# A change to a kernel

A Trainium2 kernel in raw Bass. Each change is traced through the code before it is run; then its result is given, and at the end why.

## The inputs

From the reference program:

~~~python
kernel_name = 'mk_decoder_preln_d1_seqx_r8_7954e2'
~~~

The reference program's inputs, by name, type and shape:

~~~text
x: float32 [32, 64, 128]
ctx_1024: float32 [32, 64, 128]
mask_Bx1xS2_bk0: bool [32, 1, 64]
L0_attn_wq: float32 [8, 128, 64]
L0_attn_wk: float32 [8, 128, 64]
L0_attn_wv: float32 [8, 128, 64]
L0_attn_wo: float32 [8, 64, 128]
L0_attn_w_lr: float32 [128, 2]
L0_attn_w_target: float32 [128, 128]
L0_attn_w_gates: float32 [128, 8]
L0_attn_rms_w: float32 [128]
L0_xattn_W_out: float32 [128, 128]
L0_xattn_scale: float32 []
L0_xattn_log_C: float32 []
L0_ffn_ln_gamma: float32 [128]
L0_ffn_ln_beta: float32 [128]
L0_ffn_router_w: float32 [8, 128]
L0_ffn_gate_up_w: float32 [8, 512, 128]
L0_ffn_down_w: float32 [8, 128, 256]
~~~

## The kernel

This version passes the check below. Parts that the changes do not touch are left out, as marked.

~~~python
from contextlib import ExitStack
import concourse.bass as bass
import numpy as np
from concourse import mybir
ALU = mybir.AluOpType
ACT = mybir.ActivationFunctionType
F32 = mybir.dt.float32
BF16 = mybir.dt.bfloat16
I32 = mybir.dt.int32
U8 = mybir.dt.uint8
AX_X = mybir.AxisListType.X
P = 128
BATCH, S, D = 32, 64, 128
TOK = BATCH * S
NT = TOK // P
H, DH = 8, 64
# ... lines 17 to 22 stand in the diff
ROW = 132
CAP = TOK + P
JOBS = TOPK * TOK // P + E - 1
SPARE = JOBS - TOPK * TOK // P
PARTS = 4
PART = NT // PARTS
SLOTS = E * CAP + SPARE * P
NOWHERE = 1 << 20
LN_EPS = 1e-5
RMS_EPS = float(np.finfo(np.float32).eps)
ROUTER_EPS = 1e-8
CLAMP = 10000.0
# ... lines 35 to 52 stand in the diff
    c[:, C_EDGE:C_EDGE + NT] = np.arange(NT) * P
    c[:, C_TRI:C_TRI + E * E] = np.tril(np.ones((E, E))).ravel()
    c[:, C_HALF:C_SIDE] = -0.5
    c[:, C_SIDE:] = (np.arange(P)[:, None] // S) == np.arange(2)
    b = np.zeros((P, 3 * P + S), np.float32)
    b[:, 0:P] = np.eye(P)
    b[:, P:2 * P] = np.triu(np.ones((P, P)), 1)
    b[:, 2 * P:3 * P] = 1.0
    b[:, 3 * P:] = np.where(np.arange(S) > np.arange(P)[:, None] % S, FAR, 0.0)
    row = np.zeros((P, NT, TOPK), np.int32)
    row[:] = np.arange(P)[:, None, None] + P * np.arange(NT)[:, None] + TOK * np.arange(TOPK)
    tail = np.zeros((P, ROW), np.float32)
    tail[:, 130] = np.full(P, NOWHERE, np.int32).view(np.float32)
    return c, b, row, tail
def decoder_layer(nc, x, ctx, ctxT, mask, wq, wk, wv, wo, small, woutT, guT, downT, consts,
                  bconsts, rows, tail, out):
    slots = nc.dram_tensor("slots", (SLOTS, ROW), F32, kind="Internal").ap()
    results = nc.dram_tensor("results", (TOPK * TOK, D), F32, kind="Internal").ap()
    with ExitStack() as stack:
        def sb(name, shape, dt=F32):
            return stack.enter_context(nc.sbuf_tensor(name, shape, dt))
        def sem(name):
            return stack.enter_context(nc.semaphore(name))
        cst = sb("cst", [P, C_ALL])
# ... lines 77 to 89 left out
        guT_sb = sb("guT_sb", [P, E, 2 * F])
        downT_sb = sb("downT_sb", [P, E, 2, D])
        rows_sb = sb("rows_sb", [P, NT, TOPK], I32)
        tail_sb = sb("tail_sb", [P, ROW])
        mask_sb = sb("mask_sb", [P, NT], U8)
# ... lines 95 to 101 stand in the diff
        ones_b = bcst[:, 2 * P:3 * P]
        causal_b = bcst[:, 3 * P:3 * P + S]
        warm = sb("warm", [P, 512], BF16)
        x_all = sb("x_all", [P, NT, D])
        res_all = sb("res_all", [P, NT, D])
# ... lines 107 to 118 stand in the diff
        kbd = two("kbd", [P, NJ, 2, 2, S])
        v_sb = two("v_sb", [P, 2, NJ, DH])
        egate = two("egate", [P, H])
        rowmax = two("rowmax", [P, H])
        probs = two("probs", [P, H, S])
        den = two("den", [P, H])
        fac = two("fac", [P, H])
        pT_sb = sb("pT_sb", [P, NJ, P])
        oT_sb = sb("oT_sb", [P, NJ, P])
        x1_sb = two("x1_sb", [P, D])
        stat1 = sb("stat1", [P, 6])
        mv1 = two("mv1", [P, 2])
# ... lines 131 to 137 stand in the diff
        rden = sb("rden", [P, HH, 2])
        a_sb = two("a_sb", [P, 2, HH, XD])
        aT_sb = two("aT_sb", [64, 2, 2, S])
        x2_sb = two("x2_sb", [P, D])
        stat2 = sb("stat2", [P, 6])
        mv2 = two("mv2", [P, 2])
        var2 = two("var2", [P, 2])
# ... lines 145 to 151 stand in the diff
        elog = sb("elog", [P, 2, E])
        esum = sb("esum", [P, 2])
# ... lines 154 to 158 left out
        top = sb("top", [P, 2, TOPK])
        largest = sb("largest", [P, TOPK, 2, E])
        first = sb("first", [P, TOPK, 2, E])
        pick = sb("pick", [P, TOPK, 2])
        onehot = sb("onehot", [P, 2, TOPK, E])
        both_b = sb("both_b", [P, 2, E], BF16)
        total_b = sb("total_b", [P, 2, E], BF16)
# ... lines 166 to 172 stand in the diff
        k_ps = bank[1][:, :].rearrange("p (j b k) -> p j b k", j=NJ, b=2)
        v_ps = bank[2][:, :].rearrange("p (b j e) -> p b j e", b=2, j=NJ)
# ... lines 175 to 178 left out
        b5 = bank[5]
        logit_ps = b5[:, 384:384 + E]
        rank_ps = b5[:, 256:256 + 2 * E].rearrange("p (t e) -> p t e", t=2)
        ca_ps = wide[:, 0:HH * 2 * XC].rearrange("p (h b c) -> p h b c", h=HH, b=2)
        l_x0, l_x = sem("l_x0"), sem("l_x")
        warm_ready = sem("warm_ready")
# ... lines 185 to 192 stand in the diff
        a_stat, a_mean, a_var, a_rstd, t_ready = (
            sem("a_stat"), sem("a_mean"), sem("a_var"), sem("a_rstd"), sem("t_ready"))
# ... lines 195 to 202 left out
        p_turned, pT_ready, o_done, oT_ready, wo_done = (
            sem("p_turned"), sem("pT_ready"), sem("o_done"), sem("oT_ready"), sem("wo_done"))
# ... lines 205 to 210 stand in the diff
        ca_done, rden_ready, a_ready, a_turned, aT_ready, x2_done = (
            sem("ca_done"), sem("rden_ready"), sem("a_ready"), sem("a_turned"), sem("aT_ready"),
# ... lines 213 to 219 left out
        picked = [sem(f"picked{n}") for n in range(PICK_STEPS)]
        both_ready, rank_done, place_ready, at_place, slot_sum, slot_ready = (
# ... lines 222 to 228 stand in the diff
            sem("count_done"), sem("table_step"), sem("table_done"), sem("table_ready"))
        tails_done = sem("tails_done")
# ... lines 231 to 239 left out
        g_sb = [sb(f"g_sb{k}", [P, ROW]) for k in range(RING)]
# ... lines 241 to 251 left out
        over = sb("over", [P, E, NT])
# ... lines 253 to 259 left out
        table = sb("table", [1, 2 * P], I32)
        tail_row = sb("tail_row", [1, E], I32)
        y_all = sb("y_all", [P, TOPK, NT, D])
        def after(eng, semaphore, tile):
            if isinstance(tile, int) and tile < 0:
                return
# ... lines 266 to 286 stand in the diff
                    tail_row[0:1, e:e + 1], engines=[kind], min_val=0, max_val=SLOTS - P,
                    skip_runtime_bounds_check_because="e * CAP + a count of at most TOK")
                eng.dma_start(slots[bass.ds(r, P), :], tail_sb[:, :]).then_inc(tails_done, 16)
        def load_results(eng, choice):
            for k in range(RING):
                eng.wait_ge(y_out[k], 16 * len(range(k, JOBS, RING)))
            y_v = results.rearrange("(c t p) d -> p c t d", p=P, c=TOPK)
            for n in range(PARTS):
                eng.dma_start(y_all[:, choice, n * PART:(n + 1) * PART, :],
# ... lines 296 to 298 left out
        def _(sp):
            x_v = x.rearrange("(t p) d -> p t d", p=P)
            sp.dma_start(x_all[:, 0:2, :], x_v[:, 0:2, :]).then_inc(l_x0, 16)
            sp.dma_start(small_sb[:, :], small).then_inc(l_small, 16)
# ... lines 303 to 331 stand in the diff
                after(sp, jtanh_ready, j - RING)
                after(sp, g_turned, j - RING)
                settle(sp)
                r = nc.values_load(
                    table[0:1, bass.ds(j, 1)], engines=[mybir.EngineType.SP], min_val=0,
                    max_val=SLOTS - P,
                    skip_runtime_bounds_check_because="a job of an expert starts within its "
                    "region, and of the others there are at most SPARE")
                sp.dma_start(g_sb[k][:, :], slots[bass.ds(r, P), :]).then_inc(l_job[k], 16)
            for j in range(RING):
                load_job(j, j)
            with sp.Fori(1, JOBS // RING) as lot:
# ... lines 344 to 349 left out
            for n in range(PARTS):
                sp.wait_ge(sum_step, 2 * n + 2)
                sp.dma_start(o_v[:, n * PART:(n + 1) * PART, :],
                             res_all[:, n * PART:(n + 1) * PART, :]).then_inc(stored, 16)
            sp.wait_ge(stored, 16 * PARTS)
        @block.tensor
        def _(pe):
            def mm(o, l, r, start=True, stop=True, **kw):
                return pe.matmul(o, lhsT=l, rhs=r, start=start, stop=stop, **kw)
            def turn_t(t, p):
                after(pe, t_ready, t)
                after(pe, egate_ready, t - 1)
                pe.transpose(tr_ps[:, 0:P], t_sb[p], ident).then_inc(t_turned, 1)
# ... lines 363 to 377 left out
            def gates(t, p):
                after(pe, aT_ready, t - 3)
                mm(gate_ps, tT_sb[p], wgate_sb[:, :]).then_inc(gate_done, 1)
# ... lines 381 to 398 left out
            def attend(t, p):
                after(pe, pT_ready, t)
                settle(pe)
                for j in range(NJ):
                    for b in range(2):
                        for r in range(2):
                            rows = slice(r * 64, r * 64 + 64)
                            ins = mm(oT_ps[rows, j, b * S:(b + 1) * S], v_sb[p][rows, b, j, :],
                                     pT_sb[rows, j, b * S:(b + 1) * S])
                ins.then_inc(o_done, 1)
            def project_o(t, p):
                after(pe, oT_ready, t)
                after(pe, shifted, last(t + 1))
                for j in range(NJ):
                    ins = mm(bank[3][:, 0:D], oT_sb[:, j, :], wo_sb[:, j, :],
                             start=(j == 0), stop=(j == NJ - 1))
                ins.then_inc(wo_done, 1)
            def turn_xq(t, p):
# ... lines 417 to 435 stand in the diff
                for h in range(XH):
                    ins = mm(wide[(h % 2) * 64:(h % 2) * 64 + 64,
# ... lines 438 to 440 left out
            def turn_a(t, p):
                after(pe, a_ready, t)
                if isinstance(t, int) and t == 0:
                    after(pe, tT_ready, t + 3)
                after(pe, xnT_ready, t - 1)
                settle(pe)
# ... lines 447 to 469 left out
            def route(t, p):
# ... lines 471 to 473 left out
                mm(logit_ps, xnT_sb[p], routerT_sb[:, :]).then_inc(logit_done, 1)
# ... lines 475 to 486 left out
            free_bank = wide[:, 512:1024]
            pe.wait_ge(warm_ready, 1)
            keep_warm(9, free_bank)
            def step(i, p):
                q = 1 - p
                drain = isinstance(i, int) and NT <= i < NT + 2
                if isinstance(i, int) and i < 0:
                    pe.wait_ge(l_c, 16)
                if isinstance(i, int) and i == 0:
                    keep_warm(8, free_bank)
                    pe.wait_ge(l_qk, 32)
                    pe.wait_ge(l_v, 16)
# ... lines 499 to 505 stand in the diff
                if has(i, 4):
                    route(i - 4, p)
# ... lines 508 to 515 left out
                if drain:
                    keep_warm(4 if i == NT else 7, bank[2][:, :])
# ... lines 518 to 521 left out
                if isinstance(i, int) and 0 <= i < 2:
                    keep_warm(5, free_bank)
                if drain:
                    keep_warm(3 if i == NT else 6, bank[2][:, :])
                if has(i, 2):
# ... lines 527 to 532 stand in the diff
                    project_v(i, p)
                if has(i, -1):
                    turn_t(i + 1, q)
                if drain:
                    keep_warm(3 if i == NT else 9, bank[2][:, :])
# ... lines 538 to 540 left out
                    turn_xn(i - 3, q)
                if has(i, 1):
# ... lines 543 to 549 stand in the diff
            mm(rank_ps[:, 0], ones_b, total_b[:, 1], start=False).then_inc(count_done, 1)
            pe.wait_ge(table_step, TABLE_STEPS)
            for c in range(2):
                ins = mm(bank[3][0:1, c * P:(c + 1) * P], jval[:, c:c + 1], ident)
# ... lines 554 to 556 left out
            pe.wait_ge(l_gu, 16)
            pe.wait_ge(l_down, 16)
            def turn_g(j, k, lot):
                after(pe, gT_ready, j - 1)
                pe.wait_ge(l_job[k], lot * 16 + 16)
                pe.transpose(gT_ps, g_sb[k][:, 0:D], ident).then_inc(g_turned, 1)
            def gate_up(j, k, e):
                if not job(j, -1):
                    after(pe, gT_ready, j)
                mm(gu_ps[k % 3][:, :], gT_sb[k % 3][:, :], at(guT_sb, e)).then_inc(gu_done, 1)
# ... lines 567 to 602 left out
        def _(act):
            for dst, src, done in ((cst, consts, l_c), (wk_sb, wk, l_qk),
                                   (wo_sb, wo, l_out), (woutT_sb, woutT, l_out),
                                   (mask_sb, mask, l_mask), (rows_sb, rows, l_rows)):
                act.dma_start(dst[:], src).then_inc(done, 16)
# ... lines 608 to 656 left out
            def step(i, p):
                q = 1 - p
                if isinstance(i, int) and i < 0:
                    act.wait_ge(l_small, 16)
                if isinstance(i, int) and i == 0:
                    nc.scalar.activation(xscale[:, 1:2], scal[:, 1:2], ACT.Exp).then_inc(xscale_ready, 1)
                    act.wait_ge(kbd_zeroed, 1)
                if has(i, 0):
                    evacuate_q(i, p)
                if has(i, 3):
                    turn_a(i - 3, q)
                if has(i, 0):
                    evacuate_k(i, p)
                if has(i, 4):
                    router_exp(i - 4, p)
                if has(i, 1):
                    turn_p(i - 1)
                if has(i, 0):
                    gates(i, p)
                if isinstance(i, int) and i == 2:
                    act.wait_ge(xscale_ready, 2)
                if has(i, 2):
                    cross_tanh(i - 2, p)
                    cross_exp(i - 2, p)
                if has(i, 0):
                    softmax(i, p)
                if has(i, 1):
                    turn_o(i - 1)
                if has(i, -1):
                    turn_t(i + 1, q)
                if has(i, 0):
# ... lines 688 to 694 stand in the diff
                nc.scalar.activation(jtanh[k][:, :], gu_ps[k][:, 0:F], ACT.Tanh,
# ... lines 696 to 706 left out
            def job_step(i, k, lot):
# ... lines 708 to 716 left out
        def _(dve):
            def aggregate(mv, st, st_ready, mv_ready, t):
# ... lines 719 to 740 stand in the diff
                nc.vector.tensor_copy(kbd[p][0:64, :, :, 0], k_ps[0:64]).then_inc(k0_ready, 1)
# ... lines 742 to 744 left out
            def shift(t, p):
                after(dve, max_ready, t)
                after(dve, p_turned, t - 2)
                nc.vector.tensor_tensor(probs[p], s_ps, rowmax[p].unsqueeze(2).broadcast_to([P, H, S]),
                                        ALU.subtract).then_inc(shifted, 1)
            def sum_probs(t, p):
                after(dve, probs_ready, t)
                nc.vector.tensor_reduce(den[p], probs[p], AX_X, ALU.add).then_inc(den_ready, 1)
            def factor(t, p):
                after(dve, den_ready, t)
                after(dve, egate_ready, t)
                nc.vector.scalar_tensor_tensor(out=den[p], in0=egate[p], scalar=1.0, in1=den[p],
                                               op0=ALU.add, op1=ALU.mult).then_inc(fac_sum, 1)
# ... lines 758 to 760 left out
            def weigh(t, p):
                after(dve, fac_ready, t)
                nc.vector.tensor_tensor(probs[p], probs[p], fac[p].unsqueeze(2).broadcast_to([P, H, S]),
                                        ALU.mult).then_inc(weighed, 1)
            def residual1(t, p):
                after(dve, wo_done, t)
                nc.vector.tensor_tensor(x1_sb[p], bank[3][:, 0:D], at(x_all, t),
                                        ALU.add).then_inc(x1_ready, 1)
            def take_x1_stats(t, p):
                after(dve, x1_ready, t)
                nc.vector.bn_stats(stat1[:, :], x1_sb[p]).then_inc(x1_stat, 1)
            def take_x1_mean(t, p):
                aggregate(mv1[p], stat1[:, :], x1_stat, x1_mean, t)
            def x1_variance(t, p):
                after(dve, x1_mean, t)
                nc.vector.tensor_scalar(var1[p], mv1[p][:, 1:2], LN_EPS, None,
                                        ALU.add).then_inc(x1_var, 1)
            def cross_query(t, p):
                after(dve, x1_rstd, t)
                after(dve, xq_turned, t - 2)
                nc.vector.tensor_scalar(xq_sb[p], x1_sb[p], mv1[p][:, 0:1], rstd1[p][:, 0:1],
                                        ALU.subtract, ALU.mult).then_inc(xq_ready, 1)
            def spread_query(t, p):
# ... lines 784 to 791 stand in the diff
                nc.vector.reciprocal(rden[:, :, :], ca_ps[:, :, :, XD]).then_inc(rden_ready, 1)
            def cross_weigh(t, p):
                after(dve, rden_ready, t)
                after(dve, a_turned, t - 2)
                for b in range(2):
                    ins = nc.vector.tensor_tensor(
                        a_sb[p][:, b], ca_ps[:, :, b, 0:XD],
                        rden[:, :, b:b + 1].broadcast_to([P, HH, XD]), ALU.mult)
                ins.then_inc(a_ready, 1)
            def residual2(t, p):
                after(dve, x2_done, t)
                after(dve, res_ready, t - 2)
                nc.vector.tensor_tensor(x2_sb[p], b5[:, 0:D], x1_sb[p], ALU.add).then_inc(x2_ready, 1)
            def take_x2_stats(t, p):
                after(dve, x2_ready, t)
                nc.vector.bn_stats(stat2[:, :], x2_sb[p]).then_inc(x2_stat, 1)
            def take_x2_mean(t, p):
                aggregate(mv2[p], stat2[:, :], x2_stat, x2_mean, t)
            def x2_variance(t, p):
                after(dve, x2_mean, t)
                nc.vector.tensor_scalar(var2[p][:, 0:1], mv2[p][:, 1:2], LN_EPS, None, ALU.add)
                nc.vector.tensor_scalar(var2[p][:, 1:2], mv2[p][:, 1:2], 1.0 + LN_EPS,
                                        LN_EPS * LN_EPS, ALU.mult, ALU.add).then_inc(x2_var, 1)
            def norm_x(t, p):
# ... lines 816 to 818 left out
                nc.vector.tensor_scalar(xn_sb[p], x2_sb[p], mv2[p][:, 0:1], rstd2[p][:, 1:2],
                                        ALU.subtract, ALU.mult).then_inc(xn_ready, 1)
            def norm_xhat(t, p):
                nc.vector.tensor_scalar(xhat[p], x2_sb[p], mv2[p][:, 0:1], rstd2[p][:, 0:1],
                                        ALU.subtract, ALU.mult).then_inc(xhat_ready, 1)
# ... lines 824 to 832 left out
            def choose(t, n):
# ... lines 834 to 851 left out
                elif n > 0:
# ... lines 853 to 856 left out
                    elif m == 1:
                        ins = nc.vector.tensor_tensor(
                            largest[:, k], pr[:, :, :],
                            top[:, :, k].unsqueeze(2).broadcast_to([P, 2, E]), ALU.is_ge)
                    elif m == 2:
                        ins = nc.vector.tensor_tensor(first[:, k], largest[:, k], rev2, ALU.mult)
                    elif m == 3:
                        ins = nc.vector.tensor_reduce(pick[:, k], first[:, k], AX_X, ALU.max)
                    else:
                        ins = nc.vector.tensor_tensor(
                            onehot[:, :, k], rev2, pick[:, k].unsqueeze(2).broadcast_to([P, 2, E]),
                            ALU.is_equal)
                ins.then_inc(picked[n], 2)
            def chosen(t):
                after(dve, picked[PICK_STEPS - 1], t + 1)
# ... lines 872 to 884 stand in the diff
                    nc.vector.tensor_tensor(
                        place[:, :, :], rank_ps,
                        cst[:, C_BASE:C_BASE + E].unsqueeze(1).broadcast_to([P, 2, E]),
                        ALU.add).then_inc(place_ready, 2)
                    after(dve, both_ready, t + 1)
                    nc.vector.tensor_tensor(total_b[:, :, :], total_b[:, :, :], both_b[:, :, :],
                                            ALU.add).then_inc(total_ready, 2)
                elif n == 1:
                    after(dve, place_ready, t + 1)
                    for k in range(TOPK):
                        ins = nc.vector.tensor_tensor(scratch[:, :, k], onehot[:, :, k],
                                                      place[:, :, :], ALU.mult)
                    ins.then_inc(at_place, 2)
                elif n == 2:
                    after(dve, at_place, t + 1)
                    nc.vector.tensor_reduce(slot_f[:, :, :], scratch[:, :, :, :], AX_X,
# ... lines 901 to 907 stand in the diff
                ins = nc.vector.memset(kbd[p].rearrange("p j b a k -> p (j b a k)"), 0.0)
            ins.then_inc(kbd_zeroed, 1)
            def step(i, p):
                q = 1 - p
                if isinstance(i, int) and i == 0:
# ... lines 913 to 916 left out
                    nc.vector.tensor_scalar(xscale[:, 0:1], scal[:, 0:1], float(1 / np.sqrt(XD)),
                                            None, ALU.mult).then_inc(xscale_ready, 1)
                if isinstance(i, int) and i == 1:
                    dve.wait_ge(l_c, 16)
                    dve.wait_ge(l_mask, 16)
                    nc.vector.tensor_scalar(valid[:, :], mask_sb[:, :], -1.0, 1.0, ALU.mult,
                                            ALU.add).then_inc(valid_ready, 1)
                    dve.wait_ge(valid_ready, 1)
                    nc.vector.tensor_tensor(
                        side_ok[:, :, :], valid[:, :].unsqueeze(2).broadcast_to([P, NT, 2]),
# ... lines 927 to 933 stand in the diff
                    if pair:
                        for n in steps:
                            choose(i - 5, n)
                def to_slots(n):
                    if n == 0:
                        if pair:
                            place_rows(i - 5, n)
                    elif p == 0 and has(i, 5):
# ... lines 942 to 959 stand in the diff
                    max_logit(i - 4, p)
# ... lines 961 to 1010 left out
                if pair:
# ... lines 1012 to 1015 left out
                if has(i, 1):
# ... lines 1017 to 1023 stand in the diff
            def chain(ins):
# ... lines 1025 to 1028 left out
            lane = cst[:, C_LANE:C_LANE + 1]
            chain(nc.vector.tensor_copy(counts[:, :], b5[:, 256:256 + E]))
            nc.vector.tensor_tensor(tail_row[:, :], counts[0:1, :], cst[0:1, C_BASE:C_BASE + E],
                                    ALU.add).then_inc(tail_row_ready, 1)
            chain(nc.vector.tensor_tensor(
                over[:, :, :], counts[:, :].unsqueeze(2).broadcast_to([P, E, NT]),
# ... lines 1035 to 1053 left out
            def gate(j, k):
                after(dve, jtanh_ready, j)
                nc.vector.scalar_tensor_tensor(out=jtanh[k][:, :], in0=jtanh[k][:, :], scalar=1.0,
                                               in1=gu_ps[k][:, 0:F], op0=ALU.add,
                                               op1=ALU.mult).then_inc(gated, 1)
                after(dve, gated, j)
                after(dve, h_turned, j - 3)
                nc.vector.tensor_tensor(hid[k][:, :], jtanh[k][:, :], gu_ps[k][:, F:2 * F],
                                        ALU.mult).then_inc(hid_ready, 1)
# ... lines 1063 to 1065 left out
            def scale(j, k, lot):
                after(dve, y_done, j)
                after(dve, meta_ready, j)
                if not (isinstance(j, int) and j < RING):
                    dve.wait_ge(y_out[k], lot * 16)
                nc.vector.tensor_scalar(y_sb[k][:, :], y_ps[k % 2], meta[k][:, 0:1], None,
                                        ALU.mult).then_inc(y_ready, 1)
            def job_step(i, k, lot):
                if job(i, 0):
                    if not (isinstance(i, int) and i < RING):
                        dve.wait_ge(y_out[k], lot * 16)
                    keep_meta(i, k)
                    gate(i, k % 3)
                if job(i, 2):
                    scale(i - 2, (k - 2) % RING, lot - (1 if k < 2 else 0))
            jobs_loop(dve, job_step)
            for n in range(PARTS):
                dve.wait_ge(l_y[n], 32)
                r = res_all[:, n * PART:(n + 1) * PART, :]
                for c in range(TOPK):
                    if c > 0:
                        dve.wait_ge(sum_step, 2 * n + c)
                    nc.vector.tensor_tensor(r, r, y_all[:, c, n * PART:(n + 1) * PART, :],
                                            ALU.add).then_inc(sum_step, 1)
        @block.gpsimd
# ... lines 1091 to 1140 stand in the diff
                    nc.gpsimd.tensor_tensor(at(res_all, i - 3), x2_sb[q], xhat[q],
# ... lines 1142 to 1161 stand in the diff
                    after(pool, y_ready, i - 2)
                    settle(pool)
                    nc.gpsimd.indirect_dma_start(
                        results, bass.IndirectOffsetOnAxis(meta[kk][:, 1:2].bitcast(I32), 0),
# ... lines 1166 to 1174 stand in the diff
    for i in range(-1, RING):
        step(i, i % RING, i // RING)
    with eng.Fori(1, (JOBS - 1) // RING) as lot:
        for k in range(RING):
            step(lot * RING + k, k, lot)
    for i in range((JOBS - 1) // RING * RING, JOBS + 2):
        step(i, i % RING, i // RING)
def kernel(**inputs):
    import concourse.bacc as bacc
    from concourse.bass_utils import run_bass_kernel_spmd
    a = {k: np.asarray(v) for k, v in inputs.items()}
    c, b, row, tail = constants()
    ctx = a["ctx_1024"].reshape(TOK, D)
# ... lines 1188 to 1219 left out
~~~

## The check

Each version is built for the chip and then run in the instruction-level simulator with its race detector on. The run must end, and the outputs must be finite and agree with the reference within bounds. A version can fail by a data race, a semaphore race, a deadlock, NaN or inf, wrong values, a read of memory that it has not written, or a refusal by the build. The simulator fills memory that was never written with NaN and refuses most reads of bytes that still belong to an earlier tile. The race detector takes semaphore waits and drains, with what follows from them, as order. Queue order serves between TensorE's matmuls and transposes, except in the row-tile case below; on another engine it does not order a compute instruction's write after an earlier compute instruction's read, whatever the distance. It also counts as data races, when nothing orders them, two engines on one PSUM bank and 32-partition quadrant, reads included; two matmuls from different row tiles of one tiling mode into one bank and quadrant; and two Pool instructions in which different Q7 cores both read or both write the same 16 partitions, the cores being counted from each operand's start partition. A wait on an engine's compute instruction covers its earlier compute instructions. Most reads of SBUF or PSUM bytes last written under another tensor's name are refused, padding included.

## Change 1, to the kernel above

~~~diff
--- before.py
+++ after.py
@@ -17,6 +17,7 @@
 NJ = H // 2
 XH, XD = 16, 8
 HH = XH // 2
+HG = 4
 XC = XD + 1
 E, F = 8, 256
 TOPK = 2
@@ -35,18 +36,18 @@
 FAR = -1e30
 C_ID = 0
 C_HEAD = C_ID + P
-C_BASE = C_HEAD + 8
+C_BASE = C_HEAD + HG
 C_REV = C_BASE + E
 C_LANE = C_REV + E
 C_EDGE = C_LANE + 1
 C_TRI = C_EDGE + NT
 C_HALF = C_TRI + E * E
-C_SIDE = C_HALF + 2
+C_SIDE = C_HALF + 8
 C_ALL = C_SIDE + 2
 def constants():
     c = np.zeros((P, C_ALL), np.float32)
     c[:, C_ID:C_ID + P] = np.eye(P)
-    c[:, C_HEAD:C_HEAD + 8] = (np.arange(P)[:, None] % 64 // XD) == np.arange(8)
+    c[:, C_HEAD:C_HEAD + HG] = (np.arange(P)[:, None] % 32 // XD) == np.arange(HG)
     c[:, C_BASE:C_BASE + E] = np.arange(E) * CAP
     c[:, C_REV:C_REV + E] = E - np.arange(E)
     c[:, C_LANE] = np.arange(P)
@@ -95,7 +96,7 @@
         valid = sb("valid", [P, NT])
         side_ok = sb("side_ok", [P, NT, 2])
         ident = cst[:, C_ID:C_ID + P]
-        half = cst[:, C_HALF:C_HALF + 2]
+        half = cst[:, C_HALF:C_SIDE]
         rev = cst[:, C_REV:C_REV + E]
         ident_b = bcst[:, 0:P]
         before_b = bcst[:, P:2 * P]
@@ -107,12 +108,12 @@
         def two(name, shape, dt=F32):
             t = sb(name, [shape[0], 2] + shape[1:], dt)
             return [t[:, 0], t[:, 1]]
-        ctx_sb = two("ctx_sb", [P, D])
-        ctxT_sb = two("ctxT_sb", [P, P])
-        stat = sb("stat", [P, 6])
-        mv_a = two("mv_a", [P, 2])
-        var_a = two("var_a", [P, 1])
-        rstd_a = two("rstd_a", [P, 1])
+        ctx_all = sb("ctx_all", [P, NT, D])
+        ctxT_all = sb("ctxT_all", [P, TOK])
+        stat_a = sb("stat_a", [P, NT, 6])
+        mv_a = sb("mv_a", [P, NT, 2])
+        var_a = sb("var_a", [P, NT])
+        rstd_a = sb("rstd_a", [P, NT])
         t_sb = two("t_sb", [P, D])
         tT_sb = two("tT_sb", [P, P])
         qT_sb = two("qT_sb", [P, NJ, P])
@@ -131,7 +132,7 @@
         var1 = two("var1", [P, 1])
         rstd1 = two("rstd1", [P, 1])
         xq_sb = two("xq_sb", [P, D])
-        qbd = sb("qbd", [P, 8, P])
+        qbd = sb("qbd", [P, HG, P])
         vcb = two("vcb", [P, XH, 2, XC])
         etanh = sb("etanh", [P, XH * S])
         ex_sb = two("ex_sb", [P, XH, S])
@@ -145,7 +146,7 @@
         rstd2 = two("rstd2", [P, 2])
         xn_sb = two("xn_sb", [P, D])
         xhat = two("xhat", [P, D])
-        pay = sb("pay", [P, 2, TOPK, ROW])
+        pay = two("pay", [P, 2, TOPK, ROW])
         xnT_sb = two("xnT_sb", [P, P])
         logit = sb("logit", [P, 2, E])
         nmax = sb("nmax", [P, 2])
@@ -166,7 +167,7 @@
         place = sb("place", [P, 2, E])
         scratch = sb("scratch", [P, 2, TOPK, E])
         slot_f = sb("slot_f", [P, 2, TOPK])
-        slot_i = sb("slot_i", [P, 2 * TOPK], I32)
+        slot_i = two("slot_i", [P, 2 * TOPK], I32)
         bank = [stack.enter_context(nc.psum_tensor(f"bank{n}", [P, 512], F32)) for n in range(6)]
         wide = stack.enter_context(nc.psum_tensor("wide", [P, 1024], F32))
         qk_ps = bank[0][:, :].rearrange("p (j t) -> p j t", j=NJ)
@@ -185,8 +186,7 @@
         l_c, l_b, l_small = sem("l_c"), sem("l_b"), sem("l_small")
         l_qk, l_v, l_mask, l_out = sem("l_qk"), sem("l_v"), sem("l_mask"), sem("l_out")
         l_rows, l_gu, l_down, l_tail = sem("l_rows"), sem("l_gu"), sem("l_down"), sem("l_tail")
-        l_ctx = [sem("l_ctx0"), sem("l_ctx1")]
-        l_ctxT = [sem("l_ctxT0"), sem("l_ctxT1")]
+        l_ctx, l_ctxT = sem("l_ctx"), sem("l_ctxT")
         kbd_zeroed, zeroed, bcst_ready, xscale_ready, valid_ready = (
             sem("kbd_zeroed"), sem("zeroed"), sem("bcst_ready"),
             sem("xscale_ready"), sem("valid_ready"))
@@ -205,6 +205,7 @@
         x1_ready, x1_stat, x1_mean, x1_var, x1_rstd, xq_ready = (
             sem("x1_ready"), sem("x1_stat"), sem("x1_mean"), sem("x1_var"), sem("x1_rstd"),
             sem("xq_ready"))
+        xs_half = sem("xs_half")
         xq_turned, qbd_ready, xs_done, tanh_ready, ex_ready, vcb_ready = (
             sem("xq_turned"), sem("qbd_ready"), sem("xs_done"), sem("tanh_ready"), sem("ex_ready"),
             sem("vcb_ready"))
@@ -222,7 +223,7 @@
             sem("both_ready"), sem("rank_done"), sem("place_ready"), sem("at_place"),
             sem("slot_sum"), sem("slot_ready"))
         pay_ready = sem("pay_ready")
-        scattered = sem("scattered")
+        scattered = [sem("scattered0"), sem("scattered1")]
         total_ready = sem("total_ready")
         tail_row_ready = sem("tail_row_ready")
         count_done, table_step, table_done, table_ready = (
@@ -266,21 +267,17 @@
             eng.wait_ge(semaphore, tile + 1)
         def settle(eng):
             eng.nop(nofuse=True)
-        def tiles_loop(eng, step):
-            for i in range(-1, 5):
-                step(i, i % 2)
-            with eng.Fori(2, NT // 2 - 1) as n:
-                step(n * 2 + 1, 1)
-                step(n * 2 + 2, 0)
-            for i in range(NT - 1, NT + 4):
+        def tile_steps(step):
+            for i in range(-1, NT + 4):
                 step(i, i % 2)
         def has(i, lag):
-            return not isinstance(i, int) or 0 <= i - lag < NT
+            return 0 <= i - lag < NT
         def at(t3, i):
             return t3[:, bass.ds(i, 1), :].rearrange("p a b -> p (a b)")
         def last(t):
-            return min(t, NT - 1) if isinstance(t, int) else t
+            return min(t, NT - 1)
         def fill_tails(eng, kind, part):
+            eng.wait_ge(l_tail, 16)
             eng.wait_ge(tail_row_ready, 1)
             for e in range(part * E // 2, (part + 1) * E // 2):
                 r = nc.values_load(
@@ -303,29 +300,19 @@
             sp.dma_start(wq_sb[:, :], wq).then_inc(l_qk, 16)
             sp.dma_start(wv_sb[:, :], wv).then_inc(l_v, 16)
             sp.dma_start(bcst_f[:, :], bconsts).then_inc(l_b, 16)
-            def load_ctx(t, p):
-                after(sp, vcb_ready, t - 2)
-                settle(sp)
-                sp.dma_start(ctx_sb[p], ctx[bass.ds(t * P, P), :]).then_inc(l_ctx[p], 16)
-                after(sp, xs_done, t - 2)
-                settle(sp)
-                sp.dma_start(ctxT_sb[p], ctxT[:, bass.ds(t * P, P)]).then_inc(l_ctxT[p], 16)
-            load_ctx(0, 0)
             sp.dma_start(x_all[:, 2:NT, :], x_v[:, 2:NT, :]).then_inc(l_x, 16)
-            load_ctx(1, 1)
-            for dst, src, done in ((guT_sb, guT, l_gu), (downT_sb, downT, l_down),
-                                   (tail_sb, tail, l_tail)):
+            sp.dma_start(ctx_all[:, :, :], ctx.rearrange("(t p) d -> p t d", p=P)).then_inc(l_ctx, 16)
+            for dst, src, done in ((ctxT_all, ctxT, l_ctxT), (guT_sb, guT, l_gu),
+                                   (downT_sb, downT, l_down), (tail_sb, tail, l_tail)):
                 sp.dma_start(dst[:], src).then_inc(done, 16)
-            with sp.Fori(1, NT // 2) as n:
-                load_ctx(n * 2, 0)
-                load_ctx(n * 2 + 1, 1)
             sp.wait_ge(l_tail, 16)
             for k in range(SPARE):
                 sp.dma_start(slots[E * CAP + k * P:E * CAP + (k + 1) * P, :],
                              tail_sb[:, :]).then_inc(tails_done, 16)
             fill_tails(sp, mybir.EngineType.SP, 0)
             sp.wait_ge(tails_done, 16 * (SPARE + E))
-            sp.wait_ge(scattered, 16 * TOPK * NT)
+            for k in range(2):
+                sp.wait_ge(scattered[k], 16 * TOPK * NT // 2)
             sp.wait_ge(table_ready, 1)
             def load_job(j, k):
                 after(sp, meta_ready, j - RING)
@@ -417,19 +404,25 @@
                 after(pe, xq_ready, t)
                 after(pe, logit_ready, t - 2)
                 pe.transpose(b5[:, 0:P], xq_sb[p], ident).then_inc(xq_turned, 1)
+            def head_group(t, g):
+                rows = slice(g * 32, g * 32 + 32)
+                w = HG * S
+                for b in range(2):
+                    keys = slice(t * P + b * S, t * P + (b + 1) * S)
+                    ins = mm(wide[b * S:(b + 1) * S, g * w:(g + 1) * w],
+                             ctxT_all[rows, keys], qbd[rows, :, b * S:(b + 1) * S],
+                             tile_position=(g * 32, b * S))
+                return ins
             def cross_scores(t, p):
                 after(pe, qbd_ready, t)
-                if isinstance(t, int):
-                    pe.wait_ge(l_ctxT[p], 16 * (t // 2) + 16)
-                else:
-                    pe.wait_ge(l_ctxT[p], (t - p) * 8 + 16)
-                settle(pe)
-                for f in range(2):
-                    for b in range(2):
-                        ins = mm(wide[b * S:(b + 1) * S, f * 512:(f + 1) * 512],
-                                 ctxT_sb[p][f * 64:(f + 1) * 64, b * S:(b + 1) * S],
-                                 qbd[f * 64:(f + 1) * 64, :, b * S:(b + 1) * S])
-                ins.then_inc(xs_done, 1)
+                if t == 0:
+                    pe.wait_ge(l_ctxT, 16)
+                head_group(t, 0)
+                head_group(t, 2).then_inc(xs_half, 1)
+            def cross_scores_rest(t, p):
+                after(pe, xs_half, t)
+                head_group(t, 1)
+                head_group(t, 3).then_inc(xs_done, 1)
             def cross_attend(t, p):
                 after(pe, ex_ready, t)
                 after(pe, vcb_ready, t)
@@ -499,7 +492,7 @@
                     pe.wait_ge(l_small, 16)
                     pe.wait_ge(bcst_ready, 1)
                 if isinstance(i, int) and i == 1:
-                    pe.wait_ge(zeroed, 3)
+                    pe.wait_ge(zeroed, 5)
                     pe.wait_ge(l_out, 32)
                 if has(i, 0):
                     project_q(i, p)
@@ -527,6 +520,8 @@
                     cross_scores(i - 2, p)
                 if has(i, 3):
                     cross_project(i - 3, q)
+                if has(i, 2):
+                    cross_scores_rest(i - 2, p)
                 if has(i, 1):
                     attend(i - 1, q)
                 if has(i, 0):
@@ -543,7 +538,7 @@
                     project_o(i - 1, q)
                 if p == 1 and has(i, 4):
                     rank(i - 4)
-            tiles_loop(pe, step)
+            tile_steps(step)
             pe.wait_ge(total_ready, NT)
             pe.wait_ge(place_ready, NT)
             mm(rank_ps[:, 0], ones_b, total_b[:, 0], stop=False)
@@ -688,7 +683,7 @@
                     evacuate_v(i, p)
                 if has(i, 3):
                     turn_xn(i - 3, q)
-            tiles_loop(act, step)
+            tile_steps(step)
             fill_tails(act, mybir.EngineType.Activation, 1)
             def gate(j, k, kk):
                 after(act, gu_done, j)
@@ -719,22 +714,23 @@
                 after(dve, st_ready, t)
                 settle(dve)
                 nc.vector.bn_aggr(mv, st).then_inc(mv_ready, 1)
-            def x_stats(t):
-                if isinstance(t, int) and t == 0:
+            def x_statistics(first, stop):
+                if first == 0:
                     dve.wait_ge(l_x0, 16)
-                if isinstance(t, int) and t == 2:
+                if first == XGROUPS[1][0]:
                     dve.wait_ge(l_x, 16)
-                nc.vector.bn_stats(stat[:, :], at(x_all, t)).then_inc(a_stat, 1)
-            def x_mean(t, p):
-                aggregate(mv_a[p], stat[:, :], a_stat, a_mean, t)
-            def x_var(t, p):
-                after(dve, a_mean, t)
-                nc.vector.tensor_scalar(var_a[p], mv_a[p][:, 1:2], 1.0 + RMS_EPS, RMS_EPS * LN_EPS,
-                                        ALU.mult, ALU.add).then_inc(a_var, 1)
+                for t in range(first, stop):
+                    nc.vector.bn_stats(stat_a[:, t], x_all[:, t]).then_inc(a_stat, 1)
+                for t in range(first, stop):
+                    dve.wait_ge(a_stat, t + 1)
+                    nc.vector.bn_aggr(mv_a[:, t], stat_a[:, t]).then_inc(a_mean, 1)
+                dve.wait_ge(a_mean, stop)
+                nc.vector.tensor_scalar(var_a[:, first:stop], mv_a[:, first:stop, 1], 1.0 + RMS_EPS,
+                                        RMS_EPS * LN_EPS, ALU.mult, ALU.add).then_inc(a_var, 1)
             def normalize(t, p):
-                after(dve, a_rstd, t)
+                dve.wait_ge(a_rstd, group_of(t) + 1)
                 after(dve, t_turned, t - 2)
-                nc.vector.tensor_scalar(t_sb[p], at(x_all, t), mv_a[p][:, 0:1], rstd_a[p][:, 0:1],
+                nc.vector.tensor_scalar(t_sb[p], x_all[:, t], mv_a[:, t, 0:1], rstd_a[:, t:t + 1],
                                         ALU.subtract, ALU.mult).then_inc(t_ready, 1)
             def evacuate(t, p):
                 after(dve, k_done, t)
@@ -784,8 +780,8 @@
                 after(dve, xq_turned, t)
                 after(dve, xs_done, t - 1)
                 nc.vector.tensor_tensor(
-                    qbd[:, :, :], b5[:, 0:P].unsqueeze(1).broadcast_to([P, 8, P]),
-                    cst[:, C_HEAD:C_HEAD + 8].unsqueeze(2).broadcast_to([P, 8, P]),
+                    qbd[:, :, :], b5[:, 0:P].unsqueeze(1).broadcast_to([P, HG, P]),
+                    cst[:, C_HEAD:C_HEAD + HG].unsqueeze(2).broadcast_to([P, HG, P]),
                     ALU.mult).then_inc(qbd_ready, 1)
             def cross_invert(t, p):
                 after(dve, ca_done, t)
@@ -872,13 +868,14 @@
                 nc.vector.tensor_tensor(both_b[:, :, :], onehot[:, :, 0], onehot[:, :, 1],
                                         ALU.add).then_inc(both_ready, 2)
             def row_extras(t):
-                if not (isinstance(t, int) and t < 2):
-                    dve.wait_ge(scattered, t * 32)
-                nc.vector.tensor_scalar(pay[:, :, :, D], top[:, :, :], 0.5, None, ALU.mult)
-                nc.vector.scalar_tensor_tensor(out=pay[:, :, :, D + 1], in0=top[:, :, :],
+                k, lot = t // 2 % 2, t // 4
+                if lot:
+                    dve.wait_ge(scattered[k], 64 * lot)
+                nc.vector.tensor_scalar(pay[k][:, :, :, D], top[:, :, :], 0.5, None, ALU.mult)
+                nc.vector.scalar_tensor_tensor(out=pay[k][:, :, :, D + 1], in0=top[:, :, :],
                                                scalar=0.5, in1=top[:, :, :], op0=ALU.mult,
                                                op1=ALU.mult)
-                nc.vector.tensor_copy(pay[:, :, :, D + 2].bitcast(I32), rows_sb[:, bass.ds(t, 2), :])
+                nc.vector.tensor_copy(pay[k][:, :, :, D + 2].bitcast(I32), rows_sb[:, bass.ds(t, 2), :])
             def place_rows(t, n):
                 if n == 0:
                     after(dve, rank_done, t + 1)
@@ -901,7 +898,8 @@
                                             ALU.add).then_inc(slot_sum, 2)
                 else:
                     after(dve, slot_sum, t + 1)
-                    nc.vector.tensor_copy(slot_i[:, :], slot_f[:, :, :].rearrange("p t k -> p (t k)")
+                    nc.vector.tensor_copy(slot_i[t // 2 % 2][:, :],
+                                          slot_f[:, :, :].rearrange("p t k -> p (t k)")
                                           ).then_inc(slot_ready, 2)
             nc.vector.memset(warm[:, :], 0.0).then_inc(warm_ready, 1)
             for p in range(2):
@@ -927,7 +925,7 @@
                         cst[:, C_SIDE:C_SIDE + 2].unsqueeze(1).broadcast_to([P, NT, 2]),
                         ALU.mult).then_inc(valid_ready, 1)
                 if isinstance(i, int) and i == 3:
-                    dve.wait_ge(zeroed, 3)
+                    dve.wait_ge(zeroed, 5)
                     dve.wait_ge(l_rows, 16)
                 pair = p == 1 and has(i, 4)
                 def route(*steps):
@@ -942,18 +940,16 @@
                         place_rows(i - 6, n)
                 if has(i, 4):
                     clip_logits(i - 4, p)
-                if has(i, -1):
-                    x_stats(i + 1)
+                if i == -1:
+                    x_statistics(*XGROUPS[0])
                 if has(i, 2):
                     cross_query(i - 2, p)
                 to_slots(1)
-                if has(i, -1):
-                    x_mean(i + 1, q)
                 if has(i, 0):
                     evacuate(i, p)
-                if has(i, -1):
-                    x_var(i + 1, q)
                 to_slots(2)
+                if 0 <= i < len(XGROUPS) - 1:
+                    x_statistics(*XGROUPS[i + 1])
                 if has(i, 2):
                     spread_query(i - 2, p)
                 if has(i, 4):
@@ -1017,7 +1013,7 @@
                     take_x1_mean(i - 1, q)
                 if has(i, 1):
                     x1_variance(i - 1, q)
-            tiles_loop(dve, step)
+            tile_steps(step)
             for n in range(1, 4):
                 place_rows(NT - 2, n)
             n = [0]
@@ -1091,50 +1087,48 @@
         def _(pool):
             def power(dst, src, semaphore):
                 nc.gpsimd.tensor_tensor(dst, src, half[:, 0:dst.shape[1]], ALU.pow).then_inc(semaphore, 1)
-            nc.gpsimd.memset(pay[:, :, 0, D:ROW], 0.0).then_inc(zeroed, 1)
-            nc.gpsimd.memset(pay[:, :, 1, D:ROW], 0.0).then_inc(zeroed, 1)
+            for k in range(2):
+                for c in range(TOPK):
+                    nc.gpsimd.memset(pay[k][:, :, c, D:ROW], 0.0).then_inc(zeroed, 1)
             nc.gpsimd.memset(total_b[:, :, :], 0.0).then_inc(zeroed, 1)
             def values(t, p):
-                if isinstance(t, int):
-                    pool.wait_ge(l_ctx[p], 16 * (t // 2) + 16)
-                else:
-                    pool.wait_ge(l_ctx[p], (t - p) * 8 + 16)
+                if t == 0:
+                    pool.wait_ge(l_ctx, 16)
                 after(pool, ca_done, t - 2)
                 ok = at(side_ok, t).unsqueeze(1)
                 nc.gpsimd.tensor_tensor(
                     vcb[p][:, :, :, 0:XD],
-                    ctx_sb[p].rearrange("p (h d) -> p h d", h=XH).unsqueeze(2).broadcast_to([P, XH, 2, XD]),
+                    ctx_all[:, t].rearrange("p (h d) -> p h d", h=XH).unsqueeze(2).broadcast_to([P, XH, 2, XD]),
                     ok.unsqueeze(3).broadcast_to([P, XH, 2, XD]), ALU.mult)
                 ins = nc.gpsimd.tensor_copy(vcb[p][:, :, :, XD], ok.broadcast_to([P, XH, 2]))
                 ins.then_inc(vcb_ready, 1)
-            def scatter(t):
-                after(pool, slot_ready, t)
-                after(pool, pay_ready, t)
-                settle(pool)
-                for n in range(2):
-                    for k in range(TOPK):
-                        c = n * TOPK + k
-                        nc.gpsimd.indirect_dma_start(
-                            slots, bass.IndirectOffsetOnAxis(slot_i[:, c:c + 1], 0),
-                            pay[:, n, k, :], None, bounds_check=SLOTS - 1,
-                            oob_is_err=False).then_inc(scattered, 16)
+            def scatter(pair, *parts):
+                after(pool, slot_ready, 2 * pair + 1)
+                after(pool, pay_ready, 2 * pair + 1)
+                for c in parts:
+                    nc.gpsimd.indirect_dma_start(
+                        slots, bass.IndirectOffsetOnAxis(slot_i[pair % 2][:, c:c + 1], 0),
+                        pay[pair % 2][:, c // TOPK, c % TOPK, :], None, bounds_check=SLOTS - 1,
+                        oob_is_err=False).then_inc(scattered[pair % 2], 16)
             def step(i, p):
                 q = 1 - p
                 if isinstance(i, int) and i < 0:
                     pool.wait_ge(l_c, 16)
                 if isinstance(i, int) and i == 1:
                     pool.wait_ge(valid_ready, 2)
-                if has(i, -1):
+                if -1 <= i < len(XGROUPS) - 1:
+                    first, stop = XGROUPS[i + 1]
                     after(pool, a_var, i + 1)
-                    power(rstd_a[q], var_a[q], a_rstd)
-                late = isinstance(i, int) and i == NT + 2
-                if p == 0 and has(i, 5) and not late:
-                    scatter(i - 5)
+                    power(rstd_a[:, first:stop], var_a[:, first:stop], a_rstd)
+                pair = (i - 5 - p) // 2
+                spread = 0 <= pair and i < NT + 2
+                if spread:
+                    scatter(pair, p * TOPK)
                 if has(i, 3):
                     after(pool, x2_var, i - 3)
                     power(rstd2[q], var2[q], x2_rstd)
-                if late:
-                    scatter(i - 5)
+                if i == NT + 2:
+                    scatter(pair, *range(2 * TOPK))
                 if has(i, 3):
                     after(pool, xhat_ready, i - 3)
                     settle(pool)
@@ -1142,20 +1136,23 @@
                                             ALU.add).then_inc(res_ready, 1)
                 if has(i, 1):
                     values(i - 1, q)
+                if spread:
+                    scatter(pair, p * TOPK + 1)
+                if has(i, 1):
                     after(pool, x1_var, i - 1)
                     power(rstd1[q], var1[q], x1_rstd)
                 if p == 0 and has(i, 3):
                     after(pool, xn_ready, i - 3)
-                    if not (isinstance(i, int) and i - 4 < 2):
-                        pool.wait_ge(scattered, (i - 4) * 32)
-                    settle(pool)
+                    k, lot = (i - 4) // 2 % 2, (i - 4) // 4
+                    if lot:
+                        pool.wait_ge(scattered[k], 64 * lot)
                     for n in range(2):
                         nc.gpsimd.tensor_copy(
-                            pay[:, n, :, 0:D],
+                            pay[k][:, n, :, 0:D],
                             xn_sb[n].unsqueeze(1).broadcast_to([P, TOPK, D])).then_inc(pay_ready, 1)
-                if isinstance(i, int) and i == NT + 3:
-                    scatter(i - 4)
-            tiles_loop(pool, step)
+                if i == NT + 3:
+                    scatter(NT // 2 - 1, *range(2 * TOPK))
+            tile_steps(step)
             def job_step(i, k, lot):
                 if job(i, 2):
                     kk = (k - 2) % RING
@@ -1166,9 +1163,12 @@
                         y_sb[kk][:, :], None, bounds_check=TOPK * TOK - 1,
                         oob_is_err=False).then_inc(y_out[kk], 16)
             jobs_loop(pool, job_step)
+XGROUPS = ((0, 2), (2, 6), (6, 11), (11, NT))
 PICK_STEPS = 15
 TABLE_STEPS = 12
 RING = 6
+def group_of(t):
+    return next(g for g, (first, stop) in enumerate(XGROUPS) if first <= t < stop)
 def job(i, lag):
     return not isinstance(i, int) or 0 <= i - lag < JOBS
 def jobs_loop(eng, step):
~~~

### Trace

1. Hunks in order.
- `HG = 4`; `C_HEAD` shrinks to 4 columns holding `p % 32 // 8 == h`; `C_HALF` grows to 8 columns; `half` widens.
- `ctx_all`, `ctxT_all` hold all 16 tiles; `stat_a`, `mv_a`, `var_a`, `rstd_a` are indexed by tile.
- `qbd` becomes [P, 4, P]; `pay` and `slot_i` are doubled.
- `l_ctx`, `l_ctxT` become single; `xs_half` is new; `scattered` becomes two.
- `tile_steps` unrolls i = -1..19; `fill_tails` waits for `l_tail`.
- SP: `load_ctx` is removed, whole loads replace it, waits on `scattered[k]`.
- PE: `head_group`, `cross_scores`, `cross_scores_rest` into `wide`; `zeroed` 5.
- DVE: `x_statistics`, `normalize`, `spread_query`, `row_extras`, `slot_i[...]`, step order.
- Pool: memsets, `values`, `scatter(pair, *parts)`, grouped `power`, `pay[k]` copies; `XGROUPS`, `group_of`.

2. Constants. The widest group is (6, 11) or (11, 16), 5 columns, and `half` has 8 columns of -0.5. `zeroed` receives 2×2 + 1 = 5 increments, matching both waits.

3. Scores, values. Group g contracts partitions 32g..32g+31; `qbd[p, h, tok]` is nonzero where `p % 32 // 8 == h`, so it gives head 4g+h. Output column = g·256 + h·64 + s = head·64 + s. The old form gave f·512 + h·64 + s with head 8f+h: the same layout. `keys` = t·128 + b·64 picks the same context tokens. `tile_position=(g*32, b*S)` equals the operands' start partition and the output's start partition, as the Trainium skill's "TensorE: Matmul & The Clock Gate" requires. K = 32, M = 64, N = 256 fp32, within one bank.

4. PSUM banks of `wide`. Groups 0 and 1 write columns 0..511 (first bank), groups 2 and 3 columns 512..1023 (second bank). Do two row tiles hit one bank and quadrant unordered? `cross_scores` issues groups 0 and 2, on different banks. Groups 1 and 3 follow `after(pe, xs_half, t)`, and `xs_half` sits on the last matmul of group 2, covering group 0 as well. Groups 1 and 3 are again on different banks. The b = 0 and b = 1 matmuls use different quadrants. Within one tile this is closed by the `xs_half` wait. Group 1 with `start=True` clears the bank's written bits, not data, per the Trainium skill's "PSUM — Partial Sum Buffer"; group 0 is a finished single matmul, so its values stay.

5. Neighbours on PE. `cross_project(i - 3)` now sits between the halves; `residual2` reads its result from `b5[:, 0:D]`, not `wide`. Group 0 of tile t overwrites `ca_ps(t-1)`: `qbd_ready(t)` follows `xq_turned(t)`, as the earlier writes did; the DVE order that places `cross_weigh(t-1)` is left out. `cross_attend` waits `ex_ready`, which follows ACT's read of the scores; ACT's wait on `xs_done` is left out. `xs_done` is still one increment per tile, after all four groups, and `after(dve, xs_done, t - 1)` still guards `qbd`. `keep_warm` on `free_bank` runs at i < 2, before the first scores at i = 2, in a full-array mode. No wait was lost in this hunk except the per-slot `l_ctxT`, replaced by `l_ctxT ≥ 16` at t = 0.

6. Statistics. `bn_stats` for t increments `a_stat` to t+1; `bn_aggr` waits `a_stat ≥ t+1`; the variance waits `a_mean ≥ stop` (2, 6, 11, 16). `a_var` reaches 1 at i = -1 and 2, 3, 4 at i = 0, 1, 2. Pool at step i waits `a_var ≥ i+2`: 1, 2, 3, 4, matching. `normalize(t)` waits `a_rstd ≥ group+1`: t = 0 needs 1, t = 2 needs 2 (Pool step 0), t = 6 needs 3 (step 1), t = 15 needs 4 (step 2). Each arrives by the step t-1 that needs it (for t = 0 within that step), and Pool's wait comes first in its step, on DVE work of the same step. `l_x` is awaited at group (2, 6). Each tile's columns are written once, so no overwrite hazard remains.

7. Scatter schedule. pair = (i - 5 - p)//2. i = 5: -1, none. i = 6: pair 0, parts 0 and 1. i = 7: pair 0, parts 2 and 3. i = 8, 9: pair 1. i = 16, 17: pair 5. i = 18: pair 6, all four. i = 19: pair 7, all four. Every pair gets 4×16 = 64; each semaphore totals 4×64 = 256 = 16·2·16/2, the SP wait. The waits `2*pair + 1` give `slot_ready`, `pay_ready ≥ 2*pair+2`; for pair 0 the old `scatter(1)` at i = 6 waited the same 2.

8. `pay[k]` overwrite. Pool copies at even i for tiles i-4, i-3: i = 4 is pair 0, k = 0, lot 0; i = 8 is pair 2, k = 0, lot 1, waiting `scattered[0] ≥ 64`, issued at steps 6 and 7. i = 10: pair 3 waits `scattered[1] ≥ 64` from steps 8, 9. i = 18: pair 7, lot 3, waits `scattered[1] ≥ 192` from pairs 1, 3, 5, last issued at step 17. All precede the wait on Pool's own queue. `row_extras(t)` uses the same values on DVE: t = 4 at about step 9 needs steps 6 and 7.

9. Can `scattered[k] ≥ 64·lot` be met by later increments? The Trainium skill's "DMA: Bandwidth & Descriptors" warns that DMAs in flight on one semaphore can fill each other's count. Pair 2's scatters wait `pay_ready ≥ 6`, whose copies follow Pool's wait for 64, and `slot_ready ≥ 6`, which DVE posts after its own wait in `row_extras(4)`, going by the step numbers (placing at step 9, slots at step 10). Each wait is for the full count of everything issued. The call site of `row_extras` is left out.

10. `slot_i[k]`. Pair 2's copy overwrites what pair 0's scatters read as indices. DVE has waited `scattered[0] ≥ 64` in `row_extras(4)` before it, which marks those four DMAs complete. The scatter's read of the DVE-written extras is covered by `slot_ready`, which covers earlier DVE instructions. Pad columns D+3.. are zeroed for both k and ordered through `zeroed ≥ 5` on DVE.

11. Deadlock at the tail. Pool step 18: `scatter(6)` needs `slot_ready ≥ 14`, posted at DVE step 18 (`place_rows(12, ·)`), and `pay_ready ≥ 14` from step 16. It stands after the `x2_rstd` power, where `late` stood. Step 19 needs 16, posted after DVE's loop; `row_extras(14)` needs 192 on `scattered[1]`, from step 17. No cycle appears.

12. Removed waits. `vcb_ready` and `xs_done` on SP guarded reused slots, now gone. `values` waits `l_ctx ≥ 16` once before the first read. `fill_tails` gains a wait. The `settle` dropped from `scatter` leaves two waits before a DMA; the Trainium skill does not say what the builder does with them.

13. Space per partition. Added: `ctx_all` and `ctxT_all` 16384 - 2048, `pay` +2112, statistics about 600, `qbd` -2048: about 15 KiB. Visible large tensors: `guT_sb` 16, `downT_sb` 8, `x_all` 8, `res_all` 8, `y_all` 16, `kbd` 8, `ex_sb` 8, `probs` 4, `etanh` 4, `qT_sb` 4 KiB, plus weights; roughly 130 KiB with the additions. Some declarations are left out, so no exact total, but the margin to about 208 KiB is wide.

14. Weighing. Counts, layouts and waits agree in steps 2 to 13. The riskiest new access is groups 1 and 3 writing the banks of groups 0 and 2 from other row tiles, closed by `after(pe, xs_half, t)`. Residual risks are a build refusal of the 32×64 tile or of the unsettled waits, and orders in omitted lines. The version is expected to pass.

Verdict before the run: it passes the check (chance of passing: 66 in 100).

### Result

The version passed the check. It also gave the right result on a Trainium2 chip.

## Why change 1 passed

A near version failed with a data race:

~~~text
RaceCondition: Single-core race (core 0)
READ(tail_sb) without proper synchronization with prior op WRITE(tail_sb) that updates l_tail to 16, but this READ only waited on l_tail >= 0. Both are SDMA packets (numbered per (queue, engine) ring, over the whole run, in the order their producers registered them): prior is packets on HWDGE queue of SP (qSPDynamicHW) engines 0,1,2,3,4,5,6,7,8,9,10,11,12,13,14,15 (#10 on engine 0); current is packets on HWDGE queue of Activation (qActDynamicHW) engines 0,1,2,3,4,5,6,7,8,9,10,11,12,13,14,15 (#6 on engine 0): different DMA queues, and nothing but a waited semaphore orders packets across queues. [cut]
[cut]
~~~

From that version to this one:

~~~diff
--- before.py
+++ after.py
@@ -278,4 +278,5 @@
             return min(t, NT - 1)
         def fill_tails(eng, kind, part):
+            eng.wait_ge(l_tail, 16)
             eng.wait_ge(tail_row_ready, 1)
             for e in range(part * E // 2, (part + 1) * E // 2):
~~~

The weakest place was ScalarE's read of `tail_sb`. `fill_tails(act, mybir.EngineType.Activation, 1)` issues `eng.dma_start(slots[bass.ds(r, P), :], tail_sb[:, :])`, while SP loads `tail_sb` and increments `l_tail`. The new line `eng.wait_ge(l_tail, 16)` orders the two. On SP it repeats the existing `sp.wait_ge(l_tail, 16)`.

Without it ScalarE waits only on `tail_row_ready`, which no wait links to `l_tail`. The near version's message shows this: the read "only waited on l_tail >= 0". Counting from 0, #10 on the SP queue fits the eleventh SP load, `(tail_sb, tail, l_tail)`. #6 on the Activation queue fits the first tail store after six loads. The rule comes from the message: only a waited semaphore orders packets across queues. The page cited in step 9 agrees that a DMA reading what an earlier DMA wrote must wait for its completion semaphore.

The kernel before the change had no such wait on ScalarE. The `load_ctx` loop likely protected it. Its 128-partition loads followed the tail load on SP's queue, and by the same page a completion increment lands only after that DMA engine's earlier writes. Pool and TensorE waited on `l_ctx[p]` and `l_ctxT[p]`, and that order would reach `tail_row_ready` through lines that are left out. The change removes the loop and makes the tail load SP's last input load.

The trace in hindsight. One clause is false: step 6 says that Pool's wait on `a_var` comes first in its step, but `pool.wait_ge(l_c, 16)` precedes it at i = -1 and `pool.wait_ge(valid_ready, 2)` at i = 1; the counts of that step hold. Steps 4 and 7 to 11 carried the forecast: the `xs_half` wait and the `scattered[k]` counts (64 per pair, 256 each) recount correctly. Step 12 noted only that "`fill_tails` gains a wait". It did not see that this wait is necessary on ScalarE, likely because `load_ctx` is gone, so step 14 did not list this risk. Steps 5, 6, 9 and 10 rested on left-out lines, among them `keep_warm`, ACT's wait on `xs_done`, the DVE order that places `cross_weigh(t-1)`, and the call sites of `normalize` and `row_extras`. The total in step 13, "roughly 130 KiB", was a guess. The result settles the doubts of step 14: the build accepts the 32×64 tile and the waits without `settle`. No run without `xs_half` is shown.

To carry over. When a change removes or moves DMA loads that other engines waited on, list the loads issued before them on the same queue. For loads on SP's or ScalarE's queue, check that every engine reading those buffers, by DMA too, waits on the load's own semaphore, on a chain that includes it, or on the full count of a later load on the same queue that uses the same DMA engines.
